# A change to a kernel

A Trainium2 kernel in raw Bass. Each change is traced through the code before it is run; then its result is given, and at the end why.

## The inputs

From the reference program:

~~~python
kernel_name = 'mk_flamingo_gated_d1_seqx_r4_393fa5'
~~~

The reference program's inputs, by name, type and shape:

~~~text
x: float32 [32, 128, 256]
ctx_1024: float32 [32, 128, 256]
mask_1x1xSxS2_bf1: bool [1, 1, 128, 128]
g_xattn: float32 [1]
g_ffn: float32 [1]
L0_xattn_wq: float32 [256, 256]
L0_xattn_wk: float32 [256, 256]
L0_xattn_wv: float32 [256, 256]
L0_xattn_wo: float32 [256, 256]
L0_xattn_wb1: float32 [64, 1]
L0_xattn_wb2: float32 [256, 64]
L0_xattn_wg1: float32 [64, 16]
L0_xattn_wg2: float32 [16, 64]
L0_ffn_router_w: float32 [256, 8]
L0_ffn_w1: float32 [8, 256, 512]
L0_ffn_w2: float32 [8, 512, 256]
~~~

## The kernel

This version passes the check below. Parts that the changes do not touch are left out, as marked.

~~~python
import math
import concourse.bass as bass
from concourse import mybir
from concourse.alu_op_type import AluOpType as ALU
F32 = mybir.dt.float32
BF16 = mybir.dt.bfloat16
U32 = mybir.dt.uint32
U8 = mybir.dt.uint8
ACT = mybir.ActivationFunctionType
AX = mybir.AxisListType
B, S, D = 32, 128, 256
H, DH = 16, 16
P = 128
T = 4
G = B // T
GT = T * S
KC = D // P
# ... lines 18 to 29 left out
NEG = -float(2.0 ** 100)
N_CONTEXT = 512
E, F = 8, 512
FC = F // P
TOK = B * S
REGION = TOK + P
TILES = 72
SPARE = TILES - 2 * TOK // P
TB = 4
RESULTS = TOK + TB * P
PW = D + 4
PAD_ROWS = E * REGION
A_USES = 20
EPS = 1e-5
# ... lines 44 to 51 stand in the diff
    ctx_t = ctxT.rearrange("(c p) t -> p c t", p=P)
    out_t = out.rearrange("b s d -> s b d")
    ctx = ExitStack()
    with ctx:
        def sb(name, shape, dt=F32):
            return ctx.enter_context(nc.sbuf_tensor(name, shape, dt))
        def sem(name):
            return ctx.enter_context(nc.semaphore(name))
        kparts_d = nc.dram_tensor("kparts_d", [D, 3, GT], BF16, kind="Internal").ap()
        qparts_d = nc.dram_tensor("qparts_d", [D, 3, GT], BF16, kind="Internal").ap()
        rows_d = nc.dram_tensor("rows_d", [E * REGION + SPARE * P, PW], F32, kind="Internal").ap()
        ffn_d = nc.dram_tensor("ffn_d", [2 * RESULTS, D], F32, kind="Internal").ap()
        xy = sb("xy", [P, B, D])
# ... lines 65 to 72 left out
        before = sb("before", [P, P], BF16)
# ... lines 74 to 76 left out
        gates = sb("gates", [P, 2])
        graw = sb("graw", [P, 2])
        wq_sb, wk_sb, wv_sb, wo_sb = (sb(n, [P, KC, D]) for n in ("wq_sb", "wk_sb", "wv_sb", "wo_sb"))
# ... lines 80 to 84 left out
        wb2_sb = sb("wb2_sb", [HID, D])
        base = sb("base", [P, KC])
        ctxg = sb("ctxg", [P, KC, GT])
        xn = sb("xn", [P, T, D])
# ... lines 89 to 92 left out
        hid = sb("hid", [P, PAIRS, GT])
        rest = sb("rest", [P, GT])
        krest = sb("krest", [P, GT])
        q3 = sb("q3", [P, KC, 3, GT], BF16)
        k3 = sb("k3", [P, KC, 3, GT], BF16)
        v = sb("v", [P, T, H, VWID])
        pT = sb("pT", [P, NQ, QH * P])
        stats = sb("stats", [P, T, 6])
# ... lines 101 to 106 stand in the diff
        m3T = sb("m3T", [MR * H, P], BF16)
        oS = sb("oS", [P, NQ, P])
        rden = sb("rden", [P, H])
        o = sb("o", [P, D])
        turned = sb("turned", [P, 2 * KC, P])
        stats2 = sb("stats2", [P, 6])
        mv2 = sb("mv2", [P, 2])
        rstd2 = sb("rstd2", [P, 1])
        pay = [sb(f"pay{i}", [P, PW]) for i in range(2)]
        dest = [sb(f"dest{i}", [P, 2], U32) for i in range(2)]
        logit = sb("logit", [P, E])
        top = sb("top", [P, E])
        topi = sb("topi", [P, E], U32)
        topf = sb("topf", [P, 2])
        r1 = sb("r1", [P, 4])
# ... lines 122 to 128 stand in the diff
        tokid = sb("tokid", [P, 1])
        rowf = sb("rowf", [P, 1])
        nrow = sb("nrow", [P, E, 32])
        thr = sb("thr", [P, E, 32])
        ntile = sb("ntile", [P, E])
        ends = sb("ends", [P, E])
        jump = sb("jump", [P, E])
        iotaj = sb("iotaj", [P, TILES])
        past = sb("past", [P, TILES, E])
        jumps = sb("jumps", [P, TILES, E])
        tile_e = sb("tile_e", [P, TILES])
# ... lines 140 to 146 stand in the diff
        xfT = [xnT[:, i, 0:D].rearrange("p (c t) -> p c t", c=KC) for i in range(2)]
        hT = [qT[:, i, :] for i in range(2)]
        w1t = [hid[:, KC * i:KC * (i + 1), :] for i in range(2)]
        ys = [th[:, i // 2, i % 2 * D:(i % 2 + 1) * D] for i in range(TB)]
        ymeta = [sb(f"ymeta{i}", [P, 6]) for i in range(TB)]
        ydest = [sb(f"ydest{i}", [P, 1], U32) for i in range(TB)]
        fin = [[hid[:, 2 * i + s, :] for s in range(2)] for i in range(2)]
        banks = [ctx.enter_context(nc.psum_tensor(f"bank{i}", [P, 512], F32)) for i in range(8)]
        sq_bank, sk_bank, a_bank, o_bank, u_bank = banks[0:2], banks[2:4], banks[4:6], banks[6], banks[7]
        mT_ps = u_bank[0:MR * H, 0:P // 2].bitcast(BF16)
# ... lines 157 to 161 left out
        const_pool, const_dve = sem("pool_constants"), sem("dve_constants")
        gelu_b, base_mm, base_ok = sem("wb1_gelu"), sem("base_product"), sem("base_ready")
        gates_ok = sem("gates_ready")
        ln_var, ln_rstd, xn_ok = sem("ln_variance"), sem("ln_rstd"), sem("xn_ready")
        a_done, a_free = sem("projection_done"), sem("projection_read")
# ... lines 167 to 171 left out
        m3_ok, mT_sb, m_in = sem("max_parts"), sem("max_copied"), sem("max_rows_loaded")
        st_done, exp_done, pv_done = sem("shifted_scores_done"), sem("exp_done"), sem("pv_done")
        os_ok, nat_done, o_ok = sem("strips_copied"), sem("strips_transposed"), sem("o_ready")
        turn_done, turn_sb = sem("turned_done"), sem("turned_ready")
        lo_done, lo_read = sem("output_and_logits_done"), sem("output_and_logits_read")
        m_done = sem("max_turned")
        c_done, c_read = sem("counts_done"), sem("counts_read")
# ... lines 179 to 190 stand in the diff
        f_w1 = sem("w1_of_tile")
        f_y, f_ys = sem("tile_product"), sem("tile_scaled")
        f_out = [sem(f"tile_sent_{i}") for i in range(TB)]
        e_in = [sem("result_parts_even"), sem("result_parts_odd")]
        e_add = sem("result_added")
        e_out = sem("result_stored")
        block = ctx.enter_context(nc.Block())
# ... lines 198 to 200 left out
        def _(sp):
# ... lines 202 to 215 left out
            sp.dma_start(xy[:, T:B, :], x_t[:, T:B, :]).then_inc(c_x, 16)
            def store_k(g, first):
                sp.wait_ge(k3_ok, g + 1)
                sp.sem_inc(sp_passed, 1)
                if not first:
# ... lines 221 to 227 left out
            def store_q(g, c, first):
                sp.wait_ge(q3_ok, KC * g + c + 1)
                sp.sem_inc(sp_passed, 1)
                if not first:
# ... lines 232 to 249 left out
            def group(g, par, last):
                n = T * g
                if not last:
                    sp.wait_ge(a_done, A_USES * (g + 1))
# ... lines 254 to 271 left out
            def load_w2(t):
                sp.wait_ge(st_done, NQ * (T * (G - 1) + t + 1))
                cols = slice(D // T * t, D // T * (t + 1))
# ... lines 275 to 277 left out
            with sp.Fori(0, (G - 2) // 2) as gg:
                group(2 * gg + 1, 1, False)
                group(2 * gg + 2, 0, False)
            group(G - 1, 1, True)
            load_w2(2)
            load_w2(3)
            sp.wait_ge(pad_ok, 1)
            for e in range(E):
                row = sp.value_load(padi[0:1, e:e + 1], min_val=0, max_val=E * REGION - P)
                sp.dma_start(rows_d[bass.ds(row, P), :], zrow[:]).then_inc(pad_in, 16)
            sp.wait_ge(table_ok, 1)
            sp.wait_ge(sc[0], 32 * B // 2)
            sp.wait_ge(sc[1], 32 * B // 2)
            sp.wait_ge(pad_in, 16 * E)
            sp.wait_ge(spare_in, 16 * SPARE)
            def load_tile(j, i, first):
                row = sp.value_load(tile_ru[0:1, bass.ds(j, 1)], min_val=0, max_val=E * REGION + (SPARE - 1) * P)
                if not first:
# ... lines 296 to 304 left out
            def load_result(k, i, first):
                if not first:
                    sp.wait_ge(e_add, k - 1)
                    sp.sem_inc(sp_passed, 1)
                for s in range(2):
                    sp.dma_start(fin[i][s].rearrange("p (u d) -> p u d", d=D),
                                 ffn_d[bass.ds(s * RESULTS + k * 2 * P, 2 * P), :].rearrange("(u p) d -> p u d", p=P))\
                        .then_inc(e_in[i], 16)
            def store_result(k):
                sp.wait_ge(e_add, k + 1)
                sp.sem_inc(sp_passed, 1)
                sp.dma_start(out_t[:, bass.ds(2 * k, 2), :], xy[:, bass.ds(2 * k, 2), :]).then_inc(e_out, 16)
# ... lines 317 to 327 left out
        def _(pool):
            nc.gpsimd.memset(ident[:], 0.0).then_inc(const_pool, 1)
            nc.gpsimd.memset(identb[:], 0.0).then_inc(const_pool, 1)
            nc.gpsimd.memset(before[:], 1.0).then_inc(const_pool, 1)
            pool.wait_ge(const_pool, 3)
            for m in (ident, identb):
                nc.gpsimd.affine_select(out=m[:], in_=m[:], compare_op=ALU.not_equal, fill=1.0, base=0,
                                        pattern=[[-1, P]], channel_multiplier=1).then_inc(const_pool, 1)
# ... lines 336 to 356 stand in the diff
            nc.gpsimd.iota(zrow[:, PW - 1:PW], pattern=[[0, 1]], base=TOK, channel_multiplier=1,
                           allow_small_or_imprecise_dtypes=True).then_inc(const_pool, 1)
            pool.wait_ge(const_pool, CONST_POOL)
            for i in range(SPARE):
                pool.dma_start(rows_d[PAD_ROWS + i * P:PAD_ROWS + (i + 1) * P, :], zrow[:]).then_inc(spare_in, 16)
# ... lines 362 to 367 stand in the diff
                pool.wait_ge(a_free, A_USES * g + KC)
                for c in range(KC):
                    w = (3 * KC - 1) * g + 3 * c
                    nc.gpsimd.tensor_tensor(krest[:], kT[:, c, :], k3[:, c, 0, :], ALU.subtract).then_inc(pch, 1)
                    pool.wait_ge(pch, w + 1)
                    pool.sem_inc(pool_passed, 1)
                    nc.gpsimd.tensor_copy(k3[:, c, 1, :], krest[:]).then_inc(pch, 1)
                    pool.wait_ge(pch, w + 2)
                    last = nc.gpsimd.tensor_tensor(k3[:, c, 2, :], krest[:], k3[:, c, 1, :], ALU.subtract)
                    if c < KC - 1:
# ... lines 378 to 386 stand in the diff
                for s in range(2):
# ... lines 388 to 406 stand in the diff
            for t in range(T):
# ... lines 408 to 414 stand in the diff
                pool.indirect_dma_start(ffn_d, bass.IndirectOffsetOnAxis(ap=ydest[i][:, 0:1], axis=0),
                                        ys[i], None).then_inc(f_out[i], 16)
            with pool.Fori(0, TILES // TB) as jj:
                for i in range(TB):
                    send_tile(TB * jj + i, i)
        @block.scalar
        def _(act):
            act.dma_start(xy[:, 0:T, :], x_t[:, 0:T, :]).then_inc(c_x0, 16)
            act.wait_ge(c_small, 16 * SMALL)
            nc.scalar.activation(wb1g[:], wb1_sb[:], ACT.Gelu, scale=math.log(N_CONTEXT)).then_inc(gelu_b, 1)
            nc.scalar.activation(gates[:], graw[:], ACT.Tanh).then_inc(gates_ok, 1)
            def evac(g, u, to, func=None):
                act.wait_ge(a_done, A_USES * g + u + 1)
# ... lines 428 to 430 left out
            def stage_k(g, first):
                if not first:
                    act.wait_ge(k3_ok, g)
                    act.wait_ge(kb, 16 * g)
                for c in range(KC):
                    act.wait_ge(a_done, A_USES * g + c + 1)
# ... lines 437 to 440 left out
            def stage_q(g, first):
                for c in range(KC):
                    evac(g, 2 + c, xnT[:, c, :])
                if not first:
# ... lines 445 to 452 left out
            def stage_v(g, ts=range(T)):
                for t in ts:
                    act.wait_ge(a_done, A_USES * g + 16 + t + 1)
                    nc.scalar.activation(v[:, t, :, 0:DH],
                                         a_bank[t % 2][:, 0:D].rearrange("p (h d) -> p h d", d=DH),
                                         ACT.Copy).then_inc(a_free, 1)
# ... lines 459 to 463 left out
            act.wait_ge(const_pool, CONST_POOL)
            stage_v(0)
            def slot(g, t, a, now, old1, old2):
                n = T * g + t
                if old1:
                    act.wait_ge(pv_done, NQ * n)
                    if old2:
                        act.wait_ge(nat_done, n - 1)
                    nc.scalar.activation(oS[:].rearrange("p c q -> p (c q)"), o_bank[:], ACT.Copy).then_inc(os_ok, 1)
                for c in range(NQ):
                    if now:
                        act.wait_ge(st_done, NQ * n + c + 1)
                        if old1:
                            act.wait_ge(pv_done, NQ * (n - 1) + c + 1)
                        nc.scalar.activation(pT[:, c, :], sk_bank[c % 2][:], ACT.Exp).then_inc(exp_done, 1)
                    if c == 1 and (old1 or old2):
                        a0, a1 = 0 if old1 else KC, 2 * KC if old2 else KC
                        act.wait_ge(turn_done, n)
                        nc.scalar.activation(turned[:, a0:a1, :].rearrange("p c t -> p (c t)"),
                                             u_bank[:, a0 * P:a1 * P], ACT.Copy).then_inc(turn_sb, 1)
                if a and t == 0:
                    stage_k(g + 1, False)
                    stage_q(g + 1, False)
                    hidden(g + 1, 6)
                if a and t == 1:
                    hidden(g + 1, 11)
                if a and t == 2:
                    stage_v(g + 1, (0,))
                if a and t == 3:
                    stage_v(g + 1, (2,))
                if old2:
                    act.wait_ge(gap_ok, n - 1)
                    nc.scalar.activation(r1[:, 1:2], r1[:, 0:1], ACT.Exp).then_inc(gap_exp, 1)
                if a and t == 0:
                    gate(g + 1, 0, 6)
                if a and t == 1:
                    gate(g + 1, 1, 11)
                if a and t == 2:
                    stage_v(g + 1, (1,))
                if a and t == 3:
                    stage_v(g + 1, (3,))
            for t in range(T):
                slot(0, t, True, True, t >= 1, t >= 2)
            with act.Fori(1, G - 1) as g:
                for t in range(T):
                    slot(g, t, True, True, True, True)
            act.wait_ge(st_done, NQ * T * (G - 1))
            for e in range(E):
                act.dma_start(w1_sb[:, e, :, :], w1[e, :, :].rearrange("(c p) f -> p c f", p=P)).then_inc(w1_in, 16)
            for t in range(T):
                slot(G - 1, t, False, True, True, True)
            slot(G, 0, False, False, True, True)
            slot(G, 1, False, False, False, True)
            def tile_x(j, i):
                act.wait_ge(f_xt, j + 1)
                nc.scalar.activation(xfT[i].rearrange("p c t -> p (c t)"), banks[i][:, 0:D], ACT.Copy).then_inc(f_xts, 1)
# ... lines 520 to 536 left out
        def _(dve):
            chain = [0, 0]
            def link(ins):
                chain[0] += 1
                ins.then_inc(dch, 1)
                dve.wait_ge(dch, chain[1] + chain[0])
            def layer_norm_stats(g):
                for t in range(T):
                    link(nc.vector.bn_stats(stats[:, t, :], xy[:, T * g + t, :]))
                for t in range(T):
# ... lines 547 to 560 stand in the diff
                    dve.wait_ge(qb, 16 * (KC * g - (KC - 1 - c)))
                link(nc.vector.scalar_tensor_tensor(qT[:, c, :], th[:, c, :], 1.0, qT[:, c, :], ALU.add, ALU.mult))
                link(nc.vector.tensor_scalar(q3[:, c, 0, :], qT[:, c, :], base[:, c:c + 1], None, ALU.mult))
                link(nc.vector.scalar_tensor_tensor(rest[:], qT[:, c, :], base[:, c:c + 1], q3[:, c, 0, :],
                                                    ALU.mult, ALU.subtract))
                link(nc.vector.tensor_copy(q3[:, c, 1, :], rest[:]))
                ins = nc.vector.tensor_tensor(q3[:, c, 2, :], rest[:], q3[:, c, 1, :], ALU.subtract)
                ins.then_inc(q3_ok, 1)
                if c == 0:
                    dve.wait_ge(q3_ok, KC * g + 1)
            def row_max(n, c):
                dve.wait_ge(s_done, NQ * n + c + 1)
                nc.vector.tensor_reduce(m_neg[:, QH * c:QH * (c + 1)],
                                        sq_bank[c % 2][:].rearrange("p (h k) -> p h k", h=QH),
                                        axis=AX.X, op=ALU.max, negate=True).then_inc(max_done, 1)
            def max_parts(n, first):
                dve.wait_ge(max_done, NQ * (n + 1))
                if not first:
                    dve.wait_ge(m_done, n)
                link(nc.vector.tensor_copy(m3[:, 0, :], m_neg[:]))
                link(nc.vector.tensor_tensor(m_rest[:, 0, :], m_neg[:], m3[:, 0, :], ALU.subtract))
                link(nc.vector.tensor_copy(m3[:, 1, :], m_rest[:, 0, :]))
                nc.vector.tensor_tensor(m3[:, 2, :], m_rest[:, 0, :], m3[:, 1, :], ALU.subtract).then_inc(m3_ok, 1)
            def copy_max(n, first):
                dve.wait_ge(m_done, n + 1)
                if not first:
                    dve.wait_ge(m_in, 16 * n)
                nc.vector.tensor_copy(m3T[:], mT_ps).then_inc(mT_sb, 1)
# ... lines 589 to 595 stand in the diff
            link(nc.vector.tensor_scalar(bias_b[:], mask_u[:], -NEG, NEG, ALU.mult, ALU.add))
            link(nc.vector.tensor_reduce(seen[:, 0:1], mask_u[:, 0, :], axis=AX.X, op=ALU.max))
            link(nc.vector.reciprocal(seen[:, 1:2], seen[:, 0:1]))
            link(nc.vector.tensor_tensor(seen[:, 2:3], seen[:, 0:1], seen[:, 1:2], ALU.mult))
            dve.wait_ge(gates_ok, 1)
            nc.vector.tensor_tensor(seen[:, 3:4], seen[:, 2:3], gates[:, 0:1], ALU.mult).then_inc(const_dve, 1)
            dve.wait_ge(base_mm, 1)
            link(nc.vector.tensor_scalar(base[:], o_bank[:, 0:KC], DH ** -0.5, None, ALU.mult))
            q_parts(0, 0, True)
            q_parts(0, 1, True)
            for c in range(NQ):
                row_max(0, c)
            max_parts(0, True)
            copy_max(0, True)
            row_max(1, 0)
# ... lines 611 to 623 stand in the diff
                            dve.wait_ge(turn_done, n - 1)
                        strips = u_bank[:].rearrange("p (h w) -> p h w", w=VWID)
# ... lines 626 to 635 stand in the diff
                        last = nc.vector.scalar_tensor_tensor(xy[:, n - 1, :], u_bank[:, 0:D], seen[:, 3:4],
                                                              xy[:, n - 1, :], ALU.mult, ALU.add)
                    if old2:
                        last = nc.vector.tensor_copy(logit[:], u_bank[:, D:D + E])
                    last.then_inc(lo_read, 1)
                    dve.wait_ge(lo_read, n)
# ... lines 642 to 678 stand in the diff
                nc.vector.tensor_tensor(r1[:, 0:1], top[:, 1:2], top[:, 0:1], ALU.subtract).then_inc(gap_ok, 1)
                link(nc.vector.max_index(topi[:], top[:], logit[:]))
                link(nc.vector.tensor_copy(topf[:], topi[:, 0:2]))
                for s in range(2):
# ... lines 683 to 721 stand in the diff
            for e in range(1, E):
                link(nc.vector.tensor_tensor(ends[:, e:e + 1], ends[:, e - 1:e], ntile[:, e:e + 1], ALU.add))
            link(nc.vector.tensor_scalar(jump[:], ntile[:], -float(P), float(REGION), ALU.mult, ALU.add))
            link(nc.vector.tensor_tensor(past[:], iotaj[:].unsqueeze(2).to_broadcast([P, TILES, E]),
                                         ends[:].unsqueeze(1).to_broadcast([P, TILES, E]), ALU.is_ge))
            link(nc.vector.tensor_tensor(jumps[:], past[:], jump[:].unsqueeze(1).to_broadcast([P, TILES, E]), ALU.mult))
            link(nc.vector.tensor_reduce(tile_e[:], past[:], axis=AX.X, op=ALU.add))
            link(nc.vector.tensor_scalar(tile_e[:], tile_e[:], float(E - 1), None, ALU.min))
            link(nc.vector.tensor_reduce(tile_r[:], jumps[:], axis=AX.X, op=ALU.add))
            link(nc.vector.scalar_tensor_tensor(tile_r[:], iotaj[:], float(P), tile_r[:], ALU.mult, ALU.add))
# ... lines 732 to 734 left out
            def tile_w1(j, i, first):
                e = dve.value_load(tile_eu[0:1, bass.ds(j, 1)], min_val=0, max_val=E - 1)
                if not first:
# ... lines 738 to 740 left out
            def tile_meta(j, i, jj, first):
                dve.wait_ge(f_in[i], 16 * (jj + 1))
                if not first:
                    dve.wait_ge(f_out[i], 16 * jj)
                m, row = ymeta[i], xf[i]
                w_first, w_second, e_first, tok = (row[:, D + k:D + k + 1] for k in range(4))
                nc.vector.tensor_tensor(m[:, 0:1], tile_e[:, bass.ds(j, 1)], e_first, ALU.is_equal)
                nc.vector.tensor_scalar(m[:, 4:5], tok, float(TOK), float(i * P), ALU.is_ge, ALU.mult)
                link(nc.vector.tensor_tensor(m[:, 1:2], w_first, w_second, ALU.subtract))
                nc.vector.tensor_scalar(m[:, 3:4], m[:, 0:1], -float(RESULTS), float(RESULTS), ALU.mult, ALU.add)
                nc.vector.tensor_tensor(m[:, 5:6], m[:, 4:5], tok, ALU.add)
                link(nc.vector.scalar_tensor_tensor(m[:, 2:3], m[:, 1:2], m[:, 0:1], w_second, ALU.mult, ALU.add))
                link(nc.vector.tensor_tensor(ydest[i][:], m[:, 3:4], m[:, 5:6], ALU.add))
            def tiles(jj, base_, first, last):
                chain[:] = [0, base_]
                for i in range(TB):
# ... lines 757 to 759 left out
                    if not last or i < TB - 1:
                        tile_meta(j + 1, (i + 1) % TB, jj + (i + 1) // TB, first and i < TB - 1)
                    dve.wait_ge(f_y, j + 1)
                    nc.vector.tensor_scalar(ys[i], banks[6 + i % 2][:, 0:D], ymeta[i][:, 2:3], None, ALU.mult).then_inc(f_ys, 1)
# ... lines 764 to 773 left out
            def result(k, i, kk):
                dve.wait_ge(e_in[i], 32 * (kk + 1))
                y2 = xy[:, bass.ds(2 * k, 2), :].rearrange("p u d -> p (u d)")
                nc.vector.tensor_tensor(y2, y2, fin[i][0], ALU.add).then_inc(dch, 1)
                dve.wait_ge(dch, links1 + k + 1)
                nc.vector.tensor_tensor(y2, y2, fin[i][1], ALU.add).then_inc(e_add, 1)
# ... lines 780 to 785 left out
        def _(pe):
            def use(g, u):
                if not isinstance(g, int) or A_USES * g + u >= 2:
                    pe.wait_ge(a_free, A_USES * g + u - 1)
                return a_bank[u % 2]
            def stage_k(g):
                pe.wait_ge(ctx_in, 16 * (g + 1))
                for m in range(KC):
# ... lines 794 to 797 left out
                    last.then_inc(a_done, 1)
            def stage_q(g):
                pe.wait_ge(xn_ok, g + 1)
                for c in range(KC):
                    bank = use(g, 2 + c)
                    for t in range(T):
                        last = nc.tensor.transpose(bank[:, t * P:(t + 1) * P], xn[:, t, c * P:(c + 1) * P], ident[:])
                    last.then_inc(a_done, 1)
                pe.wait_ge(a_free, A_USES * g + 4)
                for m in range(KC):
# ... lines 808 to 811 left out
                    last.then_inc(a_done, 1)
            def hidden(g, c, u, pairs):
                pe.wait_ge(a_free, A_USES * g + 6)
                for p in pairs:
                    bank = use(g, u + p)
                    nc.tensor.matmul(bank[:], g1_sb[:, p, :], qT[:, c, :], start=True, stop=True).then_inc(a_done, 1)
# ... lines 818 to 820 left out
            def gate(g, u):
                bank = use(g, u + PAIRS)
                for p in range(PAIRS):
                    pe.wait_ge(a_free, A_USES * g + u + p + 1)
                    last = nc.tensor.matmul(bank[2 * DH * p:2 * DH * (p + 1), :], g2_sb[:], hid[:, p, :],
                                            start=True, stop=True)
                last.then_inc(a_done, 1)
            def stage_v(g, ts=range(T)):
                for t in ts:
                    bank = use(g, 16 + t)
                    for c in range(KC):
                        last = nc.tensor.matmul(bank[:, 0:D], ctxg[:, c, t * P:(t + 1) * P], wv_sb[:, c, :],
                                                start=c == 0, stop=c == KC - 1)
                    last.then_inc(a_done, 1)
            def bias(bank, side):
                nc.tensor.matmul(bank[:], identb[:], bias_b[:, side, :].unsqueeze(1).to_broadcast([P, QH, P]),
                                 start=True, stop=False)
            def scores(n, g, par, t, c):
                if not isinstance(n, int) or NQ * n + c >= 2:
# ... lines 840 to 851 left out
            def shifted(n, par, t, c):
                if not isinstance(n, int) or NQ * n + c >= 2:
# ... lines 854 to 863 left out
            def values(n, t, c, old1):
                pe.wait_ge(exp_done, NQ * n + c + 1)
                if c == 0 and old1:
# ... lines 867 to 871 left out
            def max_rows(n):
                pe.wait_ge(m3_ok, n + 1)
                pe.sem_inc(pe_passed, 1)
# ... lines 875 to 881 left out
            pe.wait_ge(const_pool, CONST_POOL)
# ... lines 883 to 887 left out
            stage_v(0)
# ... lines 889 to 895 left out
            def bank_read(n, now):
                if now:
                    pe.wait_ge(mT_sb, n + 1)
                if not isinstance(n, int) or n >= 3:
                    pe.wait_ge(c_read, n - 2)
# ... lines 901 to 903 left out
            def slot(g, par, t, a, now, nxt, nxt2, old1, old2):
                n = T * g + t
                for c in range(NQ):
                    if nxt and c < NQ - 2:
                        scores_of(g, par, t, 1, c + 2)
                    if now:
                        shifted(n, par, t, c)
                        if c:
                            values(n, t, c - 1, old1)
                    if c == 0 and old1:
                        pe.wait_ge(os_ok, n)
                        bank_read(n, now)
                        for k in range(NQ):
                            last = nc.tensor.transpose(u_bank[:, k * P:(k + 1) * P], oS[:, k, :], ident[:])
                        last.then_inc(nat_done, 1)
                    if c == 1 and (old1 or old2):
                        if old1:
# ... lines 921 to 923 left out
                        if old2:
                            pe.wait_ge(x2_ok, n - 1)
                        for k in range(2 * KC):
                            of = (o, pay[t % 2])[k // KC]
                            if (old1, old2)[k // KC]:
                                last = nc.tensor.transpose(u_bank[:, k * P:(k + 1) * P], of[:, k % KC * P:(k % KC + 1) * P],
                                                           ident[:])
                        last.then_inc(turn_done, 1)
                if old1 or old2:
                    pe.wait_ge(turn_sb, n)
                    for k in range(KC):
                        if old1:
                            last = nc.tensor.matmul(u_bank[:, 0:D], turned[:, k, :], wo_sb[:, k, :],
                                                    start=k == 0, stop=k == KC - 1)
                    for k in range(KC):
                        if old2:
                            last = nc.tensor.matmul(u_bank[:, D:D + E], turned[:, KC + k, :], wr_sb[:, k, :],
                                                    start=k == 0, stop=k == KC - 1)
                    last.then_inc(lo_done, 1)
                if now:
                    values(n, t, NQ - 1, old1)
                if a and t == 0:
                    stage_k(g + 1)
                if a and t == 1:
# ... lines 948 to 953 stand in the diff
                    pe.wait_ge(lo_read, n)
                else:
                    pe.wait_ge(mT_sb, n + 1)
                if nxt:
                    max_rows(n + 1).then_inc(m_done, 1)
                if a and t == 0:
# ... lines 960 to 967 stand in the diff
                    scores_of(g, par, t, 2, 1)
                if old2:
                    pe.wait_ge(hot_ok, n - 1)
                    if nxt:
                        pe.wait_ge(mT_sb, n + 2)
                    nc.tensor.matmul(u_bank[:, D:D + E], before[:], hotb[:], start=True, stop=True)
                    nc.tensor.matmul(u_bank[:, D + E:D + 2 * E], ones_b[:], hotb[:], start=True, stop=True)\
# ... lines 975 to 979 left out
                if a and t == 2:
                    stage_v(g + 1, (1,))
            for t in range(T):
                slot(0, 0, t, True, True, True, True, t >= 1, t >= 2)
            with pe.Fori(0, (G - 2) // 2) as gg:
                for par in (1, 0):
                    for t in range(T):
                        slot(2 * gg + 2 - par, par, t, True, True, True, True, True, True)
            for t in range(T):
                slot(G - 1, 1, t, False, True, t < T - 1, t < T - 2, True, True)
            slot(G, 0, 0, False, False, False, False, True, True)
            slot(G, 0, 1, False, False, False, False, False, True)
            pe.wait_ge(c_read, B)
            pe.wait_ge(w2_in, 16 * E * T)
            pe.wait_ge(table_ok, 1)
            def tile_x(j, i, k, jj):
                pe.wait_ge(f_in[k], 16 * (jj + 1))
                if not isinstance(j, int) or j >= 2:
# ... lines 998 to 1001 left out
            def tile_h(j, i):
                pe.wait_ge(f_xts, j + 1)
                pe.wait_ge(f_w1, j + 1)
                if not isinstance(j, int) or j >= 2:
# ... lines 1006 to 1011 left out
            def tile_y(j, i):
                e = pe.value_load(tile_eu[0:1, bass.ds(j, 1)], min_val=0, max_val=E - 1)
                pe.wait_ge(f_hs, j + 1)
                if not isinstance(j, int) or j >= 2:
                    pe.wait_ge(f_ys, j - 1)
                for f in range(FC):
                    last = nc.tensor.matmul(banks[6 + i][:, 0:D], hT[i][:, f * P:(f + 1) * P],
# ... lines 1019 to 1038 left out
def kernel(x, ctx_1024, mask_1x1xSxS2_bf1, g_xattn, g_ffn, L0_xattn_wq, L0_xattn_wk, L0_xattn_wv, L0_xattn_wo,
# ... lines 1040 to 1052 left out
    arrays = {
        "x": np.asarray(x),
        "ctxT": np.asarray(ctx_1024).reshape(TOK, D).T,
# ... lines 1056 to 1077 left out
    args.append(nc.dram_tensor("out_0", (B, S, D), F32, kind="ExternalOutput").ap())
# ... lines 1079 to 1081 left out
~~~

## The check

Each version is built for the chip and then run in the instruction-level simulator with its race detector on. The run must end, and the outputs must be finite and agree with the reference within bounds. A version can fail by a data race, a semaphore race, a deadlock, NaN or inf, wrong values, a read of memory that it has not written, or a refusal by the build. The simulator fills memory that was never written with NaN and refuses most reads of bytes that still belong to an earlier tile.

## Change 1, to the kernel above

~~~diff
--- before.py
+++ after.py
@@ -44,8 +44,8 @@
 SMALL = 9
 CONST_POOL = 18
 META_LINKS = 3
-LINKS = 84
-VS, VL, VW, VQ, VQ2 = 0, 1, 1, 1, 0
+ROUTE = 3
+LINKS = 60
 def build(nc, x, ctxT, mask, maskT, gx, gf, wqT, wkT, wvT, woT, wb1, wb2T, gate1, gate2, wr, w1, w2, out):
     from contextlib import ExitStack
     x_t = x.rearrange("b s d -> s b d")
@@ -101,6 +101,7 @@
         mv = sb("mv", [P, T, 2])
         rstd = sb("rstd", [P, T])
         half = sb("half", [P, T])
+        minus1 = sb("minus1", [P, 1])
         m_neg = sb("m_neg", [P, H])
         m_rest = sb("m_rest", [P, 2, H])
         m3 = sb("m3", [P, MR, H], BF16)
@@ -122,7 +123,6 @@
         hot = sb("hot", [P, 3, E])
         hotb = sb("hotb", [P, E], BF16)
         iota8 = sb("iota8", [P, E])
-        region0 = sb("region0", [P, E])
         count = sb("count", [P, E])
         pos = sb("pos", [P, 3, E])
         destf = sb("destf", [P, 2])
@@ -140,7 +140,6 @@
         tile_r = sb("tile_r", [P, TILES])
         tile_eu = sb("tile_eu", [P, TILES], U32)
         tile_ru = sb("tile_ru", [P, TILES], U32)
-        padf = sb("padf", [P, E])
         padi = sb("padi", [P, E], U32)
         zrow = sb("zrow", [P, PW])
         xf = [(q3, k3)[i // 2][:, i % 2, :, :].rearrange("p a t -> p (a t)").bitcast(F32)[:, 0:PW] for i in range(TB)]
@@ -179,12 +178,12 @@
         l2_var, l2_rstd, x2_ok = sem("ln2_variance"), sem("ln2_rstd"), sem("x2_ready")
         gap_ok, gap_exp = sem("gap_ready"), sem("gap_exp")
         hot_ok = sem("hot_ready")
-        dest_ok = sem("dest_ready")
+        dest_ok, rows_ok = sem("weights_ready"), sem("row_numbers_ready")
         sc = [sem("rows_sent_even"), sem("rows_sent_odd")]
         pad_ok, pad_in, spare_in = sem("padding_index"), sem("padding_sent"), sem("spare_tiles_sent")
         table_ok = sem("tile_table")
         sp_passed, pool_passed, dve_passed, pe_passed = (sem(n) for n in ("sp_passed", "pool_passed", "dve_passed", "pe_passed"))
-        dch, ach, pch = sem("dve_chain"), sem("act_chain"), sem("pool_chain")
+        dch, pch, rch = sem("dve_chain"), sem("k_split_chain"), sem("routing_chain")
         f_in = [sem(f"tile_loaded_{i}") for i in range(TB)]
         f_xt, f_xts = sem("tile_transposed"), sem("tile_xT_ready")
         f_h, f_hs = sem("hidden_done"), sem("hidden_silu")
@@ -336,21 +335,21 @@
             nc.gpsimd.affine_select(out=before[:], in_=before[:], compare_op=ALU.is_gt, fill=0.0, base=0,
                                     pattern=[[1, P]], channel_multiplier=-1).then_inc(const_pool, 1)
             nc.gpsimd.memset(half[:], -0.5).then_inc(const_pool, 1)
+            nc.gpsimd.memset(minus1[:], -1.0).then_inc(const_pool, 1)
             nc.gpsimd.memset(v[:], 0.0).then_inc(const_pool, 1)
-            pool.wait_ge(const_pool, 8)
+            pool.wait_ge(const_pool, 9)
             nc.gpsimd.memset(v[:, :, :, DH:DH + 1], 1.0).then_inc(const_pool, 1)
             nc.gpsimd.iota(iota8[:], pattern=[[1, E]], base=0, channel_multiplier=0,
                            allow_small_or_imprecise_dtypes=True).then_inc(const_pool, 1)
-            nc.gpsimd.iota(region0[:], pattern=[[REGION, E]], base=0, channel_multiplier=0,
-                           allow_small_or_imprecise_dtypes=True).then_inc(const_pool, 1)
             nc.gpsimd.iota(tokid[:], pattern=[[0, 1]], base=0, channel_multiplier=1,
                            allow_small_or_imprecise_dtypes=True).then_inc(const_pool, 1)
-            nc.gpsimd.iota(thr[:], pattern=[[0, E], [P, 32]], base=0, channel_multiplier=0,
+            nc.gpsimd.iota(thr[:], pattern=[[REGION, E], [P, 32]], base=0, channel_multiplier=0,
                            allow_small_or_imprecise_dtypes=True).then_inc(const_pool, 1)
             nc.gpsimd.iota(iotaj[:], pattern=[[1, TILES]], base=0, channel_multiplier=0,
                            allow_small_or_imprecise_dtypes=True).then_inc(const_pool, 1)
             nc.gpsimd.memset(zrow[:], 0.0).then_inc(const_pool, 1)
-            nc.gpsimd.memset(count[:], 0.0).then_inc(const_pool, 1)
+            nc.gpsimd.iota(count[:], pattern=[[REGION, E]], base=0, channel_multiplier=0,
+                           allow_small_or_imprecise_dtypes=True).then_inc(const_pool, 1)
             nc.gpsimd.iota(rowf[:], pattern=[[0, 1]], base=0, channel_multiplier=1,
                            allow_small_or_imprecise_dtypes=True).then_inc(const_pool, 1)
             pool.wait_ge(const_pool, CONST_POOL - 1)
@@ -362,6 +361,14 @@
             def rstd_of(g):
                 pool.wait_ge(ln_var, g + 1)
                 nc.gpsimd.tensor_tensor(rstd[:], mv[:, :, 1], half[:], ALU.pow).then_inc(ln_rstd, 1)
+            def layer_norm(g, first):
+                pool.wait_ge(ln_rstd, g + 1)
+                if not first:
+                    pool.wait_ge(a_done, A_USES * (g - 1) + 4)
+                for t in range(T):
+                    ins = nc.gpsimd.tensor_scalar(xn[:, t, :], xy[:, T * g + t, :], mv[:, t, 0:1], rstd[:, t:t + 1],
+                                                  ALU.subtract, ALU.mult)
+                ins.then_inc(xn_ok, 1)
             def split_k(g, first):
                 pool.wait_ge(k3_high, g + 1)
                 pool.sem_inc(pool_passed, 1)
@@ -378,9 +385,29 @@
                         last.then_inc(pch, 1)
                         pool.wait_ge(pch, w + 3)
                 last.then_inc(k3_ok, 1)
-            def rstd2_of(r):
+            def normalise2(r, i, earlier):
                 pool.wait_ge(l2_var, r + 1)
                 nc.gpsimd.tensor_tensor(rstd2[:], mv2[:, 1:2], half[:, 0:1], ALU.pow).then_inc(l2_rstd, 1)
+                pool.wait_ge(l2_rstd, r + 1)
+                if not isinstance(earlier, int) or earlier > 0:
+                    pool.wait_ge(sc[i], 32 * earlier)
+                nc.gpsimd.tensor_scalar(pay[i][:, 0:D], xy[:, r, :], mv2[:, 0:1], rstd2[:, 0:1],
+                                        ALU.subtract, ALU.mult).then_inc(x2_ok, 1)
+            def weights(r, i):
+                pool.wait_ge(gap_exp, r + 1)
+                nc.gpsimd.tensor_scalar(r1[:, 2:3], r1[:, 1:2], 1.0, None, ALU.add).then_inc(rch, 1)
+                pool.wait_ge(rch, ROUTE * r + 1)
+                nc.gpsimd.tensor_tensor(r1[:, 3:4], r1[:, 2:3], minus1[:], ALU.pow).then_inc(rch, 1)
+                pool.wait_ge(rch, ROUTE * r + 2)
+                nc.gpsimd.tensor_tensor(pay[i][:, D:D + 1], r1[:, 3:4], gates[:, 1:2], ALU.mult).then_inc(rch, 1)
+                pool.wait_ge(rch, ROUTE * r + 3)
+                nc.gpsimd.tensor_tensor(pay[i][:, D + 1:D + 2], pay[i][:, D:D + 1], r1[:, 1:2], ALU.mult)
+                nc.gpsimd.tensor_copy(pay[i][:, D + 3:D + 4], tokid[:])
+                nc.gpsimd.tensor_scalar(tokid[:], tokid[:], float(S), None, ALU.add)
+                pool.wait_ge(rows_ok, r + 1)
+                pool.sem_inc(pool_passed, 1)
+                nc.gpsimd.tensor_copy(pay[i][:, D + 2:D + 3], topf[:, 0:1])
+                nc.gpsimd.tensor_copy(dest[i][:], destf[:]).then_inc(dest_ok, 1)
             def send(r, i):
                 pool.wait_ge(dest_ok, r + 1)
                 pool.sem_inc(pool_passed, 1)
@@ -388,19 +415,22 @@
                     pool.indirect_dma_start(rows_d, bass.IndirectOffsetOnAxis(ap=dest[i][:, s:s + 1], axis=0),
                                             pay[i][:], None).then_inc(sc[i], 16)
             rstd_of(0)
+            layer_norm(0, True)
             split_k(0, True)
-            def slot(g, t, a, old1, old3):
+            def slot(g, t, a, old1, old2):
                 n = T * g + t
                 if a and t == 0:
                     rstd_of(g + 1)
-                if old3:
-                    send(n - 3, (t + 1) % 2)
+                    layer_norm(g + 1, False)
                 if old1:
-                    rstd2_of(n - 1)
+                    normalise2(n - 1, (t + 1) % 2, 2 * g + (t - 1) // 2)
+                if old2:
+                    weights(n - 2, t % 2)
+                    send(n - 2, t % 2)
                 if a and t == 0:
                     split_k(g + 1, False)
             for t in range(T):
-                slot(0, t, True, t >= 1, t >= 3)
+                slot(0, t, True, t >= 1, t >= 2)
             with pool.Fori(1, G - 1) as g:
                 for t in range(T):
                     slot(g, t, True, True, True)
@@ -408,7 +438,6 @@
                 slot(G - 1, t, False, True, True)
             slot(G, 0, False, True, True)
             slot(G, 1, False, False, True)
-            slot(G, 2, False, False, True)
             def send_tile(j, i):
                 pool.wait_ge(f_ys, j + 1)
                 pool.sem_inc(pool_passed, 1)
@@ -547,14 +576,6 @@
                     dve.sem_inc(dve_passed, 1)
                     link(nc.vector.bn_aggr(mv[:, t, :], stats[:, t, :]))
                 nc.vector.tensor_scalar(mv[:, :, 1], mv[:, :, 1], EPS, None, ALU.add).then_inc(ln_var, 1)
-            def layer_norm(g, first):
-                dve.wait_ge(ln_rstd, g + 1)
-                if not first:
-                    dve.wait_ge(a_done, A_USES * (g - 1) + 4)
-                for t in range(T):
-                    ins = nc.vector.tensor_scalar(xn[:, t, :], xy[:, T * g + t, :], mv[:, t, 0:1], rstd[:, t:t + 1],
-                                                  ALU.subtract, ALU.mult)
-                ins.then_inc(xn_ok, 1)
             def q_parts(g, c, first):
                 dve.wait_ge(a_free, A_USES * g + (11 if c == 0 else 16))
                 if not first:
@@ -589,7 +610,6 @@
             nc.vector.memset(stack[KR:KR + MR, 0, 1, :, :].bitcast(F32), TWO_ONES).then_inc(const_dve, 1)
             dve.wait_ge(c_x0, 16)
             layer_norm_stats(0)
-            layer_norm(0, True)
             nc.vector.memset(ones_b[:], 1.0).then_inc(const_dve, 1)
             nc.vector.memset(stack[KR:KR + MR, 1, 1, :, :].bitcast(F32), TWO_ONES).then_inc(const_dve, 1)
             dve.wait_ge(c_small, 16 * SMALL)
@@ -611,13 +631,11 @@
             dve.wait_ge(mT_sb, 1)
             dve.wait_ge(const_pool, CONST_POOL)
             dve.wait_ge(const_dve, 4)
-            def slot(g, t, a, nxt, nxt2, old1, old2, old3, reused):
+            def slot(g, t, a, nxt, nxt2, old1, old2):
                 n = T * g + t
                 for c in range(NQ):
                     if nxt and c < NQ - 1:
                         row_max(n + 1, c + 1)
-                    if c == 0 and old2:
-                        normalise2(n - 2, t % 2, 2 * g + t // 2 - 1, reused)
                     if c == 0 and old1:
                         dve.wait_ge(nat_done, n)
                         if old2:
@@ -626,10 +644,14 @@
                         link(nc.vector.reciprocal(rden[:], strips[:, :, DH]))
                         nc.vector.tensor_tensor(o[:].rearrange("p (h d) -> p h d", d=DH), strips[:, :, 0:DH],
                                                 rden[:].unsqueeze(2).to_broadcast([P, H, DH]), ALU.mult).then_inc(o_ok, 1)
-                    extra(c, g, t, a, n, old3)
+                    if c == 0 and a and t == 0:
+                        layer_norm_stats(g + 1)
+                    if c == 1 and a and t == 1:
+                        q_parts(g + 1, 0, False)
+                    if c == 0 and a and t == 2:
+                        q_parts(g + 1, 1, False)
                 if nxt:
                     max_parts(n + 1, False)
-                extra(4, g, t, a, n, old3)
                 if old1 or old2:
                     dve.wait_ge(lo_done, n)
                     if old1:
@@ -642,37 +664,24 @@
                 if nxt:
                     copy_max(n + 1, False)
                 if old2:
+                    if not isinstance(n, int) or n >= 3:
+                        dve.wait_ge(dest_ok, n - 2)
                     experts_of(n - 2)
-                extra(5, g, t, a, n, old3)
                 if nxt2:
                     row_max(n + 2, 0)
-                extra(6, g, t, a, n, old3)
                 if old2:
                     dve.wait_ge(c_done, n - 1)
-                    link(nc.vector.tensor_tensor(pos[:, 0, :], u_bank[:, D:D + E], count[:], ALU.add))
+                    nc.vector.tensor_tensor(pos[:, 0, :], u_bank[:, D:D + E], count[:], ALU.add)
                     nc.vector.tensor_tensor(count[:], u_bank[:, D + E:D + 2 * E], count[:], ALU.add).then_inc(c_read, 1)
+                    dve.wait_ge(c_read, n - 1)
+                    link(nc.vector.tensor_tensor(pos[:, 1:3, :], pos[:, 0:1, :].to_broadcast([P, 2, E]), hot[:, 0:2, :],
+                                                 ALU.mult))
+                    nc.vector.tensor_reduce(destf[:], pos[:, 1:3, :], axis=AX.X, op=ALU.add).then_inc(rows_ok, 1)
                 if old1:
                     link(nc.vector.bn_stats(stats2[:], xy[:, n - 1, :]))
                     dve.sem_inc(dve_passed, 1)
                     link(nc.vector.bn_aggr(mv2[:], stats2[:]))
                     nc.vector.tensor_scalar(mv2[:, 1:2], mv2[:, 1:2], EPS, None, ALU.add).then_inc(l2_var, 1)
-            def extra(w, g, t, a, n, old3):
-                if w == VS and a and t == 0:
-                    layer_norm_stats(g + 1)
-                if w == VL and a and t == 0:
-                    layer_norm(g + 1, False)
-                if w == VW and old3:
-                    weights_and_rows(n - 3, (t + 1) % 2)
-                if w == VQ and a and t == 1:
-                    q_parts(g + 1, 0, False)
-                if w == VQ2 and a and t == 2:
-                    q_parts(g + 1, 1, False)
-            def normalise2(r, i, kth, reused):
-                dve.wait_ge(l2_rstd, r + 1)
-                if reused:
-                    dve.wait_ge(sc[i], 32 * kth)
-                nc.vector.tensor_scalar(pay[i][:, 0:D], xy[:, r, :], mv2[:, 0:1], rstd2[:, 0:1],
-                                        ALU.subtract, ALU.mult).then_inc(x2_ok, 1)
             def experts_of(r):
                 dve.sem_inc(dve_passed, 1)
                 link(nc.vector.max(top[:], logit[:]))
@@ -683,39 +692,20 @@
                     ins = nc.vector.tensor_scalar(hot[:, s, :], iota8[:], topf[:, s:s + 1], None, ALU.is_equal)
                 link(ins)
                 nc.vector.tensor_tensor(hotb[:], hot[:, 0, :], hot[:, 1, :], ALU.add).then_inc(hot_ok, 1)
-            def weights_and_rows(r, i):
-                dve.wait_ge(c_read, r + 1)
-                link(nc.vector.tensor_tensor(pos[:, 0, :], pos[:, 0, :], region0[:], ALU.add))
-                for s in range(2):
-                    ins = nc.vector.tensor_tensor(pos[:, 1 + s, :], pos[:, 0, :], hot[:, s, :], ALU.mult)
-                link(ins)
-                link(nc.vector.tensor_reduce(destf[:], pos[:, 1:3, :], axis=AX.X, op=ALU.add))
-                nc.vector.tensor_copy(dest[i][:], destf[:])
-                dve.wait_ge(gap_exp, r + 1)
-                link(nc.vector.tensor_scalar(r1[:, 2:3], r1[:, 1:2], 1.0, None, ALU.add))
-                link(nc.vector.reciprocal(r1[:, 3:4], r1[:, 2:3]))
-                link(nc.vector.tensor_scalar(pay[i][:, D:D + 1], r1[:, 3:4], gates[:, 1:2], None, ALU.mult))
-                nc.vector.tensor_tensor(pay[i][:, D + 1:D + 2], pay[i][:, D:D + 1], r1[:, 1:2], ALU.mult)
-                nc.vector.tensor_copy(pay[i][:, D + 2:D + 3], topf[:, 0:1])
-                nc.vector.tensor_copy(pay[i][:, D + 3:D + 4], tokid[:])
-                nc.vector.tensor_scalar(tokid[:], tokid[:], float(S), None, ALU.add).then_inc(dest_ok, 1)
-                dve.wait_ge(dest_ok, r + 1)
             for t in range(T):
-                slot(0, t, True, True, True, t >= 1, t >= 2, t >= 3, False)
+                slot(0, t, True, True, True, t >= 1, t >= 2)
             first_links = chain[0]
             with dve.Fori(1, G - 1) as g:
                 chain[:] = [0, first_links + (g - 1) * LINKS]
                 for t in range(T):
-                    slot(g, t, True, True, True, True, True, True, True)
+                    slot(g, t, True, True, True, True, True)
                 assert chain[0] == LINKS, chain[0]
             chain[:] = [0, first_links + (G - 2) * LINKS]
             for t in range(T):
-                slot(G - 1, t, False, t < T - 1, t < T - 2, True, True, True, True)
-            slot(G, 0, False, False, False, True, True, True, True)
-            slot(G, 1, False, False, False, False, True, True, True)
-            slot(G, 2, False, False, False, False, False, True, True)
-            link(nc.vector.tensor_tensor(padf[:], count[:], region0[:], ALU.add))
-            nc.vector.tensor_copy(padi[:], padf[:]).then_inc(pad_ok, 1)
+                slot(G - 1, t, False, t < T - 1, t < T - 2, True, True)
+            slot(G, 0, False, False, False, True, True)
+            slot(G, 1, False, False, False, False, True)
+            nc.vector.tensor_copy(padi[:], count[:]).then_inc(pad_ok, 1)
             link(nc.vector.tensor_tensor(nrow[:], count[:].unsqueeze(2).to_broadcast([P, E, 32]), thr[:], ALU.is_gt))
             link(nc.vector.tensor_reduce(ntile[:], nrow[:], axis=AX.X, op=ALU.add))
             link(nc.vector.tensor_copy(ends[:, 0:1], ntile[:, 0:1]))
@@ -948,6 +938,8 @@
                     hidden(g + 1, 1, 11, range(PAIRS // 2))
                 if a and t == 3:
                     stage_v(g + 1, (2,))
+                if a and t == 2:
+                    stage_v(g + 1, (0,))
                 if nxt2:
                     scores_of(g, par, t, 2, 0)
                 if old1 or old2:
@@ -960,8 +952,6 @@
                     stage_q(g + 1)
                 if a and t == 1:
                     hidden(g + 1, 1, 11, range(PAIRS // 2, PAIRS))
-                if a and t == 2:
-                    stage_v(g + 1, (0,))
                 if a and t == 3:
                     stage_v(g + 1, (3,))
                 if nxt2:
~~~

### Trace

1. Hunks in diff order:
- Constants: `LINKS` 84→60, new `ROUTE = 3`; `VS..VQ2` go.
- Buffers: `minus1` arrives, `region0` and `padf` go. Semaphores: `rows_ok` and `rch` arrive, `ach` goes.
- Pool constants: a `minus1` memset, `wait_ge(const_pool, 9)`, `thr` stepped by `REGION`, `count` by iota.
- Pool gains `layer_norm` (`xn`), `normalise2` (`pay[i]`, `sc`), `weights` (`r1`, `pay`, `tokid`, `dest`); `send` moves to r = n-2 and one slot goes.
- DVE loses those three; it writes `destf` in its own slot, waits `dest_ok`, and copies `count` to `padi`.
- PE: `stage_v(g + 1, (0,))` moves earlier in slot t = 2.

2. Constant count. Three memsets, two `affine_select` on the identities and one on `before` make 6; `half` 7, `minus1` 8, `v` 9, so wait 9 covers the zeroing of `v` before its ones column. Then ones 10, `iota8` 11, `tokid` 12, `thr` 13, `iotaj` 14, `zrow` 15, `count` 16, `rowf` 17 = `CONST_POOL - 1`, last `zrow` column 18. Closed.

3. Does `assert chain[0] == LINKS` hold? Per group: `layer_norm_stats` 8; two `q_parts` of 4, 8; `max_parts` 3×4 = 12; `reciprocal` 4; `experts_of` 4×4 = 16 (max, max_index, topf, hot); the `pos` product 4; `bn_stats`/`bn_aggr` 8. Sum 60. The old extra six per slot for `weights_and_rows` give 84, so the count is consistent.

4. Row arithmetic. `count` starts at e·REGION, with REGION = 4096+128 = 4224. `pos[:,0,:]` is rank plus absolute base; multiplied by the one-hots and reduced, it gives the same rows as before. `thr` is REGION·e + 128k, so `is_gt` still counts ceil(tokens/128). `padi` at most 4224e + 4096 = (e+1)·REGION - P, within `max_val`. Values below 2^24 are exact in fp32.

5. The first `pos` add lost its link. It reads `count`, which the next DVE instruction overwrites. Could that be hazardous? DVE is a strict FIFO by the Trainium skill's PSUM page, and both instructions walk the same columns in order, but no wait stands between them, and whether the race detector accepts this overwrite is left open here. `dve.wait_ge(c_read, n - 1)` then precedes the product's read of `pos[:,0,:]` and any further read of `count`; the second add cannot complete ahead of the first. The product is linked before the reduce. PE's rewrite of `u_bank` waits `c_read`, reached after both PSUM reads.

6. `normalise2` buffers. r = n-1, i = (t+1)%2 = r%2. `earlier` = 2g + (t-1)//2: n=1, 0 (skipped); n=3, 1; n=4, 2-1 = 1; n=32, 16-1 = 15, always r//2. Each send adds 32 to `sc[i]`; sends to i issued so far are r-2, r-4, …, exactly r//2, so no later increment can satisfy the wait. This also frees `dest[i]` and the metadata columns before `weights(r)`. PE's earlier read of the same `pay` reached `turn_done`, logits, `gap_ok`, `gap_exp` and then that send.

7. Can DVE overwrite `mv2` while Pool reads it for r = n-1? The next `bn_aggr` is at the end of DVE slot n+1, behind `lo_done` n+1; PE's matching transposes waited `x2_ok` ≥ n, the increment of `normalise2(n-1)`. Closed. `xy[:, r, :]` is read after `l2_var`, which follows its final attention update. `mv` and `xn`: `layer_norm(g)` leads through `xn_ok`, PE and ACT to DVE's `q_parts(g, …)`, which precedes the next stats; `xn` is guarded by `a_done` 20(g-1)+4, the transposes.

8. `weights` operands. `r1[:,1:2]` follows `gap_exp`. `gates` is written by ACT before `gap_exp`, and DVE waited `gates_ok` before producing `l2_var`. `minus1` was waited at 18. The three `rch` steps give 3r+1, 3r+2, 3r+3, matching `ROUTE`. `tokid` is read, then stepped, on the same partitions; the next read comes after the `dest_ok` wait in `send`. Each Q7 core does its own 16 partitions in order, so an instruction finished on all cores implies the earlier ones finished. All operands are SBUF, and `pow` in `tensor_tensor` is already Pool's form for `rstd`. The sum 1 + exp is at least 1, so power -1 is finite.

9. Reuse of `topf`, `destf`, `r1`. At slot n DVE waits `dest_ok` ≥ n-2, meaning `weights(n-3)` completed: n=3 waits 1, n=33 waits 31. Every rewrite (`top`, gap, `topf`, `destf`) follows that wait, and ACT's next exp follows the new `gap_ok`. `rows_ok` n-1 follows the reduce. At n=2 there is no earlier reader.

10. Cycle search. DVE slot n needs Pool slot n-1's weights, which need DVE slot n-1 and ACT's `gap_exp` n-2 of slot n-1. Pool slot 4g runs `layer_norm(g+1)` before its weights, so PE `stage_q` gets `xn_ok` without awaiting this slot's `gap_exp`, although ACT issues that exp after `stage_q`. `split_k(g+1)` comes after weights; its result feeds the next group's scores, wanted only in slots 4g+2 and later. No cycle appears. At the start, `layer_norm(0)` needs only DVE's first stats, before `split_k(0)`.

11. PE's moved `stage_v`. Use 16 waits `a_free` 20(g+1)+15, reached by ACT's work of slot t=1. Use order 16, 17, 18, 19 remains (t=2 then t=3), and the bank's previous reader, use 14, is covered. The gate call on PE for u=11 is in left-out lines; the printed t=1 hidden calls place its predecessors earlier.

12. End. Pool slot(G,1) handles r=31, and DVE the same; `sc` totals 16×32 = 512 each, SP's value. `padi` reads `count` after the `c_read` 32 wait. Pad writes and the last sends were already unordered, on disjoint rows. Whether a left-out line still names `ach` or `region0` cannot be seen; no printed one does.

13. Forecast: no fault stands. The riskiest new access is Pool's read of `topf`, `destf` and `r1` beside DVE's next routing step, closed by `dve.wait_ge(dest_ok, n - 2)`; the `mv2` read is closed through `x2_ok` and `lo_done`. A pass is expected.

Verdict before the run: it passes the check (chance of passing: 85 in 100).

### Result

The version passed the check.

## Why change 1 passed

A near version failed with a data race:

~~~text
RaceCondition: Single-core race (core 0)
READ(topf) without proper synchronization with prior op WRITE(topf) which is DVE instruction #1018, but this READ is only synchronized with DVE instructions through #1016.
Prior Instruction I-2937 : DVE TensorCopy wait:S[dve_chain]>=482 out=[dt.float32@topf_set:[[2, 128], [1, 2]]] in=[dt.uint32@topi_set:[[8, 128], [1, 2]]]  update:S[dve_chain]++1
Current Instruction I-1272 :  PL TensorCopy out=[dt.float32@pay1_set+258:[[260, 128], [1, 1]]] in=[dt.float32@topf_set:[[2, 128], [1, 1]]] 
~~~

From that version to this one:

~~~diff
--- before.py
+++ after.py
@@ -403,9 +403,9 @@
                 pool.wait_ge(rch, ROUTE * r + 3)
                 nc.gpsimd.tensor_tensor(pay[i][:, D + 1:D + 2], pay[i][:, D:D + 1], r1[:, 1:2], ALU.mult)
-                nc.gpsimd.tensor_copy(pay[i][:, D + 2:D + 3], topf[:, 0:1])
                 nc.gpsimd.tensor_copy(pay[i][:, D + 3:D + 4], tokid[:])
                 nc.gpsimd.tensor_scalar(tokid[:], tokid[:], float(S), None, ALU.add)
                 pool.wait_ge(rows_ok, r + 1)
                 pool.sem_inc(pool_passed, 1)
+                nc.gpsimd.tensor_copy(pay[i][:, D + 2:D + 3], topf[:, 0:1])
                 nc.gpsimd.tensor_copy(dest[i][:], destf[:]).then_inc(dest_ok, 1)
             def send(r, i):
~~~

The change moves the read of `topf` from DVE, where `link(nc.vector.tensor_copy(topf[:], topi[:, 0:2]))` waited on the writer, to Pool, so it needs a cross-engine wait covering that write. The rule, from the code and the message: a wait covers only DVE instructions up to the one whose increment satisfies it.

`gap_exp` is too early for this. ACT's exp waits `gap_ok`, which DVE increments on the subtract into `r1[:, 0:1]`. `max_index` and the copy into `topf` come after it. In the near version the read stood before `pool.wait_ge(rows_ok, r + 1)`. In a Pool slot that first calls `normalise2(n - 1, ...)`, its wait on `l2_var`, which DVE raises later in the same slot than `rows_ok`, already covers the write; only Pool's last slot, `slot(G, 1, False, False, True)`, has `gap_exp` alone, and `pay1` in the message fits its r = 31. Its message names the pair: I-2937, DVE TensorCopy writing `topf`, is #1018, and I-1272, the Pool copy into `pay1`, is synchronized only through #1016. Two instructions short fits the subtract as #1016, which is likely, as the message does not name it.

Here the same copy stands after that wait. `rows_ok` is incremented by the reduce into `destf`, after the linked `topf` copy, the linked `hot` writes and the linked `pos` product. Reuse is kept right by `dve.wait_ge(dest_ok, n - 2)` before `experts_of(n - 2)`: `dest_ok` is incremented on Pool's last instruction in `weights`. Whether Pool would read an old expert index on a chip in the near version was not run.

The trace in hindsight. The forecast rests mainly on step 9, whose `dest_ok` wait protects the rewrite of `topf`, `destf` and `r1`. That is only one direction: step 9 ties `rows_ok` to the reduce and never says that the `topf` write comes before it, and step 13 names the rewrite guard as the closing line. The read of `topf` after its write, where the near version failed, was left unargued. The counts of 18, 60, 512 and 15 recount correctly. Step 11 leaves PE's second gate call to left-out lines, and step 12 leaves other uses of `ach` and `region0` there; the pass settles both for the checker, and the deadlock search of step 10 as well.

To carry over. When a read moves to another engine, check that the wait before it covers that very buffer's write, as the increment of the write itself or of a later compute instruction on the same engine does, since a semaphore raised midway through the producer's routine, as `gap_ok` here, covers only what came earlier.
